# A change to a kernel

A Trainium2 kernel in Tile. Each change is traced through the code before it is run; then its result is given, and at the end why.

## The reference

~~~python
import numpy as np
import jax
import jax.numpy as jnp
def _softmax(x, axis=-1):
    return jax.nn.softmax(x, axis=axis)
def _gelu(x):
    return jax.nn.gelu(x, approximate=True)
def _silu(x):
    return jax.nn.silu(x)
def _sigmoid(x):
    return jax.nn.sigmoid(x)
def _layernorm(x, axis=-1, eps=1e-05):
    m = jnp.mean(x, axis=axis, keepdims=True)
    v = jnp.var(x, axis=axis, keepdims=True)
    return (x - m) / jnp.sqrt(v + eps)
def _scatter_add(tgt, idx, src, axis=0):
    return tgt.at[idx].add(src)
def _segment_sum(src, seg, n):
    return jax.ops.segment_sum(src, seg, n)
kernel_name = 'mk_gnn_resnorm_d1_gnn_r8_91c47e'
def setup_inputs(seed: int=0):
    np.random.seed(seed)
    _w = jnp.asarray
    def _rec_inputs():
        import jax
        import jax.numpy as jnp
        _gk = jax.random.key(seed)
        x = -0.000202 + 1 * jax.random.normal(jax.random.fold_in(_gk, 1), (6250, 128), jnp.float32)
        _s = jax.random.randint(jax.random.fold_in(_gk, 2), (50000,), 0, 6250, jnp.int32)
        _d = jax.random.randint(jax.random.fold_in(_gk, 3), (50000,), 0, 6250, jnp.int32)
        _loop = jnp.arange(6250, dtype=jnp.int32)
        src = jnp.concatenate([_s, _d, _loop])
        dst = jnp.concatenate([_d, _s, _loop])
        _o = jnp.argsort(dst, stable=True)
        src = src[_o]
        dst = dst[_o]
        edge_attr_64 = 4.13306e-05 + 1.00011 * jax.random.normal(jax.random.fold_in(_gk, 11), (106250, 64), jnp.float32)
        edge_weight = jax.random.uniform(jax.random.fold_in(_gk, 13), (106250,), jnp.float32, 0.0, 999.999)
        node_vec = jax.random.uniform(jax.random.fold_in(_gk, 14), (6250,), jnp.float32, 0.0, 999.994)
        return (x, src, dst, edge_attr_64, edge_weight, node_vec)
    x, src, dst, edge_attr_64, edge_weight, node_vec = _rec_inputs()
    def _L0_gnn_setup():
        import math
        import jax, jax.numpy as jnp
        import numpy as np
        N, E, D, MSG, TDIM, H = (6250, 125000, 128, 64, 32, 2)
        ED = MSG + TDIM
        def _transformer_conv(h, edge_attr, src, dst, Wq, bq, Wk, bk, Wv, bv, We, Ws, bs):
            n = h.shape[0]
            C = Wq.shape[1] // H
            q = (h @ Wq + bq).reshape(n, H, C)
            k = (h @ Wk + bk).reshape(n, H, C)
            v = (h @ Wv + bv).reshape(n, H, C)
            e = (edge_attr @ We).reshape(-1, H, C)
            kj = k[src] + e
            alpha = jnp.einsum('ehc,ehc->eh', q[dst], kj) / jnp.sqrt(jnp.asarray(C, h.dtype))
            amax = jax.lax.stop_gradient(jax.ops.segment_max(alpha, dst, num_segments=n))
            ex = jnp.exp(alpha - amax[dst])
            den = jax.ops.segment_sum(ex, dst, num_segments=n)
            a = ex / den[dst]
            out = jax.ops.segment_sum((v[src] + e) * a[:, :, None], dst, num_segments=n)
            return out.reshape(n, H * C) + h @ Ws + bs
        key = jax.random.key(seed)
        ks = jax.random.split(key, 32)
        f32 = jnp.float32
        nrm = lambda k, shp, s=1.0: jax.random.normal(k, shp, f32) * s
        x = nrm(ks[0], (N, D))
        last_update = jax.random.uniform(ks[1], (N,), f32, 0.0, 1000.0)
        edge_index = jax.random.randint(ks[2], (2, E), 0, N, dtype=jnp.int32)
        t = jax.random.uniform(ks[3], (E,), f32, 0.0, 1000.0)
        msg = nrm(ks[4], (E, MSG))
        s_in = 1.0 / math.sqrt(D)
        s_ed = 1.0 / math.sqrt(ED)
        def conv_params(kbase):
            kk = jax.random.split(kbase, 9)
            return dict(Wq=nrm(kk[0], (D, D), s_in), bq=jnp.zeros((D,), f32), Wk=nrm(kk[1], (D, D), s_in), bk=jnp.zeros((D,), f32), Wv=nrm(kk[2], (D, D), s_in), bv=jnp.zeros((D,), f32), We=nrm(kk[3], (ED, D), s_ed), Ws=nrm(kk[4], (D, D), s_in), bs=jnp.zeros((D,), f32))
        p1 = conv_params(ks[5])
        p2 = conv_params(ks[6])
        inp = {'x': x, 'last_update': last_update, 'edge_index': edge_index, 't': t, 'msg': msg, 'time_w': nrm(ks[7], (TDIM,)), 'time_b': nrm(ks[8], (TDIM,), 0.1), 'bn_g': jnp.ones((D,), f32), 'bn_b': jnp.zeros((D,), f32)}
        for name, p in (('1', p1), ('2', p2)):
            for k2, v2 in p.items():
                inp[k2 + name] = v2
        return inp
    _L0_gnn_all = _L0_gnn_setup()
    _L0_gnn_in = {k: v for k, v in _L0_gnn_all.items() if k in ('time_w', 'time_b', 'Wq1', 'bq1', 'Wk1', 'bk1', 'Wv1', 'bv1', 'We1', 'Ws1', 'bs1', 'Wq2', 'bq2', 'Wk2', 'bk2', 'Wv2', 'bv2', 'We2', 'Ws2', 'bs2', 'bn_g', 'bn_b')}
    del _L0_gnn_all
    return {'x': x, 'src': src, 'dst': dst, 'edge_attr_64': edge_attr_64, 'edge_weight': edge_weight, 'node_vec': node_vec, 'L0_gnn_time_w': _L0_gnn_in['time_w'], 'L0_gnn_time_b': _L0_gnn_in['time_b'], 'L0_gnn_Wq1': _L0_gnn_in['Wq1'], 'L0_gnn_bq1': _L0_gnn_in['bq1'], 'L0_gnn_Wk1': _L0_gnn_in['Wk1'], 'L0_gnn_bk1': _L0_gnn_in['bk1'], 'L0_gnn_Wv1': _L0_gnn_in['Wv1'], 'L0_gnn_bv1': _L0_gnn_in['bv1'], 'L0_gnn_We1': _L0_gnn_in['We1'], 'L0_gnn_Ws1': _L0_gnn_in['Ws1'], 'L0_gnn_bs1': _L0_gnn_in['bs1'], 'L0_gnn_Wq2': _L0_gnn_in['Wq2'], 'L0_gnn_bq2': _L0_gnn_in['bq2'], 'L0_gnn_Wk2': _L0_gnn_in['Wk2'], 'L0_gnn_bk2': _L0_gnn_in['bk2'], 'L0_gnn_Wv2': _L0_gnn_in['Wv2'], 'L0_gnn_bv2': _L0_gnn_in['bv2'], 'L0_gnn_We2': _L0_gnn_in['We2'], 'L0_gnn_Ws2': _L0_gnn_in['Ws2'], 'L0_gnn_bs2': _L0_gnn_in['bs2'], 'L0_gnn_bn_g': _L0_gnn_in['bn_g'], 'L0_gnn_bn_b': _L0_gnn_in['bn_b']}
def reference(x, src, dst, edge_attr_64, edge_weight, node_vec, L0_gnn_time_w, L0_gnn_time_b, L0_gnn_Wq1, L0_gnn_bq1, L0_gnn_Wk1, L0_gnn_bk1, L0_gnn_Wv1, L0_gnn_bv1, L0_gnn_We1, L0_gnn_Ws1, L0_gnn_bs1, L0_gnn_Wq2, L0_gnn_bq2, L0_gnn_Wk2, L0_gnn_bk2, L0_gnn_Wv2, L0_gnn_bv2, L0_gnn_We2, L0_gnn_Ws2, L0_gnn_bs2, L0_gnn_bn_g, L0_gnn_bn_b):
    import jax
    import jax.numpy as jnp
    def _L0_gnn_ref(x, last_update, edge_index, t, msg, time_w, time_b, Wq1, bq1, Wk1, bk1, Wv1, bv1, We1, Ws1, bs1, Wq2, bq2, Wk2, bk2, Wv2, bv2, We2, Ws2, bs2, bn_g, bn_b):
        import math
        import jax, jax.numpy as jnp
        import numpy as np
        N, E, D, MSG, TDIM, H = (6250, 125000, 128, 64, 32, 2)
        ED = MSG + TDIM
        def _transformer_conv(h, edge_attr, src, dst, Wq, bq, Wk, bk, Wv, bv, We, Ws, bs):
            n = h.shape[0]
            C = Wq.shape[1] // H
            q = (h @ Wq + bq).reshape(n, H, C)
            k = (h @ Wk + bk).reshape(n, H, C)
            v = (h @ Wv + bv).reshape(n, H, C)
            e = (edge_attr @ We).reshape(-1, H, C)
            kj = k[src] + e
            alpha = jnp.einsum('ehc,ehc->eh', q[dst], kj) / jnp.sqrt(jnp.asarray(C, h.dtype))
            amax = jax.lax.stop_gradient(jax.ops.segment_max(alpha, dst, num_segments=n))
            ex = jnp.exp(alpha - amax[dst])
            den = jax.ops.segment_sum(ex, dst, num_segments=n)
            a = ex / den[dst]
            out = jax.ops.segment_sum((v[src] + e) * a[:, :, None], dst, num_segments=n)
            return out.reshape(n, H * C) + h @ Ws + bs
        src, dst = (edge_index[0], edge_index[1])
        rel_t = last_update[src] - t
        rel_t_enc = jnp.cos(rel_t[:, None] * time_w[None, :] + time_b)
        edge_attr = jnp.concatenate([rel_t_enc, msg], axis=-1)
        h = _transformer_conv(x, edge_attr, src, dst, Wq1, bq1, Wk1, bk1, Wv1, bv1, We1, Ws1, bs1)
        mu = h.mean(axis=0)
        var = ((h - mu) ** 2).mean(axis=0)
        h = (h - mu) / jnp.sqrt(var + 1e-05) * bn_g + bn_b
        h = jax.nn.relu(h)
        return _transformer_conv(h, edge_attr, src, dst, Wq2, bq2, Wk2, bk2, Wv2, bv2, We2, Ws2, bs2)
    edge_index = jnp.stack([src, dst])
    x = _layernorm(x + _L0_gnn_ref(x, node_vec, edge_index, edge_weight, edge_attr_64, L0_gnn_time_w, L0_gnn_time_b, L0_gnn_Wq1, L0_gnn_bq1, L0_gnn_Wk1, L0_gnn_bk1, L0_gnn_Wv1, L0_gnn_bv1, L0_gnn_We1, L0_gnn_Ws1, L0_gnn_bs1, L0_gnn_Wq2, L0_gnn_bq2, L0_gnn_Wk2, L0_gnn_bk2, L0_gnn_Wv2, L0_gnn_bv2, L0_gnn_We2, L0_gnn_Ws2, L0_gnn_bs2, L0_gnn_bn_g, L0_gnn_bn_b), axis=-1)
    return x
~~~

## The kernel

This version passes the check below. Parts that the changes do not touch are left out, as marked.

~~~python
from contextlib import ExitStack
import concourse.bass as bass
import concourse.tile as tile
from concourse import mybir
from concourse._compat import with_exitstack
F32 = mybir.dt.float32
I32 = mybir.dt.int32
AF = mybir.ActivationFunctionType
OP = mybir.AluOpType
AX = mybir.AxisListType
P = 128
D = 128
H = 2
C = D // H
# ... lines 15 to 17 left out
GT = 4
GE = GT * P
# ... lines 20 to 34 left out
T = 8
CE = T * P
NN = P // H
NC = 105
EW = ED + 1
MID = P // 2 - 1
BITS = 8
EC = ED + 2 * BITS
# ... lines 43 to 50 stand in the diff
    nc = tc.nc
    N = x.shape[0]
    E = src.shape[0]
    NB = -(-N // P)
    NP = NB * P
    NF = N // P
    NR = N - NF * P
    EP = next(p for p in range(P, 0, -1) if E % p == 0)
    EC = E // EP
    G = E // GE + NB
    const = ctx.enter_context(tc.tile_pool(name="const", bufs=1))
    dram = ctx.enter_context(tc.tile_pool(name="dram", bufs=1, space=bass.MemoryType.DRAM))
# ... lines 63 to 71 left out
    nc.gpsimd.iota(jp, pattern=[[1, P]], base=0, channel_multiplier=-1)
    ident = const.tile([P, P], F32, name="ident")
    nc.vector.tensor_scalar(ident, jp, 0.0, None, op0=OP.is_equal)
    before = const.tile([P, P], F32, name="before")
    nc.vector.tensor_scalar(before, jp, 0.0, None, op0=OP.is_gt)
    ones = const.tile([P, P], F32, name="ones")
    nc.vector.memset(ones, 1.0)
    row = const.tile([P, 1], F32, name="row")
    nc.gpsimd.iota(row, pattern=[[0, 1]], base=0, channel_multiplier=1, allow_small_or_imprecise_dtypes=True)
# ... lines 81 to 84 left out
        nc.sync.dma_start(t, bass.AP(tensor=ap.tensor, offset=ap.offset, ap=[[0, P], [1, n]]))
# ... lines 86 to 146 left out
    with tc.tile_pool(name="ow", bufs=2) as ow, tc.tile_pool(name="ops", bufs=1, space=bass.MemoryType.PSUM) as ops:
# ... lines 148 to 168 left out
        nc.gpsimd.iota(gi, pattern=[[1, G]], base=0, channel_multiplier=0, allow_small_or_imprecise_dtypes=True)
# ... lines 170 to 173 left out
        rows = const.tile([P, G], I32, name="rows")
        nc.vector.tensor_scalar(rows, blk, float(P), row, op0=OP.mult, op1=OP.add)
# ... lines 176 to 194 left out
    def project(c, b0, n, hT, kv_d, qt_d, work, psum):
        wq, bqs, wkvs, bkvs, _ = wt[c]
# ... lines 197 to 212 left out
    with tc.tile_pool(name="pw", bufs=2) as pw, tc.tile_pool(name="pps", bufs=2, space=bass.MemoryType.PSUM) as pps:
        for b0 in range(0, NB, 4):
            n = min(4, NB - b0)
            pt = pps.tile([P, GE], F32, name="pt")
# ... lines 217 to 223 left out
    with tc.tile_pool(name="rw", bufs=3) as rwp:
# ... lines 225 to 238 left out
    srcs = const.tile([P, G, GT], I32, name="srcs")
# ... lines 240 to 337 left out
                keep = work.tile([P, H], F32, name="keep")
# ... lines 339 to 345 left out
                    pp = p_pt.tile([P, GT, P], F32, name="pp")
                    for t in range(GT):
                        nc.tensor.transpose(pp[:, t, :], s[:, h, t * P:(t + 1) * P], ident)
                    pt = work.tile([P, GT, P], F32, name="pt")
# ... lines 350 to 374 left out
    with ExitStack() as bs:
        one = bs.enter_context(tc.tile_pool(name="bn1", bufs=1))
        pw = bs.enter_context(tc.tile_pool(name="bnw", bufs=2))
        pps = bs.enter_context(tc.tile_pool(name="bnp", bufs=2, space=bass.MemoryType.PSUM))
        hT = one.tile([P, NP], F32, name="hT")
        for b0 in range(0, NB, 4):
# ... lines 381 to 384 left out
            pt = pps.tile([P, GE], F32, name="pt")
# ... lines 386 to 391 left out
        nc.vector.tensor_scalar(hT, hT, mu, None, op0=OP.subtract)
# ... lines 393 to 398 left out
        scale = one.tile([P, 1], F32, name="scale")
        nc.vector.reciprocal(scale, std)
        nc.vector.tensor_mul(scale, scale, bng)
        for b0 in range(0, NB, 4):
# ... lines 403 to 407 left out
    with tc.tile_pool(name="ln", bufs=2) as ln:
        nb = 7
        for b0 in range(0, NB, nb):
# ... lines 411 to 428 left out
            full = min(n, NF - b0)
# ... lines 430 to 435 left out
def load_features(nc, pl, mw, x, node_vec):
    N = x.shape[0]
    NF = N // P
    NR = N - NF * P
    xall = pl.xall = pl.hT[:, :NF * D].rearrange("p (b d) -> p b d", d=D)
    pl.cuts = list(zip(range(0, NF, 12), [*range(12, NF, 12), NF]))
    for b0, b1 in pl.cuts:
# ... lines 443 to 450 left out
def pass_features(nc, pl, mw, dram, N):
    NF = pl.xall.shape[1]
    pl.xv_d = dram.tile([N, 1 + D], F32, name="xv_d")
    rows = mw.tile([P, NF, 1 + D], F32, name="fxrows", bufs=1)
    nc.vector.tensor_copy(rows[:, :, 0], pl.times)
    to = pl.xv_d[:NF * P, :].rearrange("(p b) d -> p b d", b=NF)
    for i, (b0, b1) in enumerate(pl.cuts):
# ... lines 458 to 462 left out
def room(nc, pl, const, c, w, brief=None):
# ... lines 464 to 468 left out
    pl.raw[c] = (wq, wk, web, bq, bk)
    pl.web[c] = web
    pl.ws[c] = ws
# ... lines 472 to 480 left out
    nc.sync.dma_start(t, bass.AP(tensor=ap.tensor, offset=ap.offset, ap=[[0, P], [1, n]]))
    return t
def load_others(nc, pl, const, conv2, bn_g, bn_b):
    for i, (to, ap) in enumerate(pl.later):
# ... lines 485 to 487 left out
    pl.bs2 = broadcast(nc, const, "fbs2", conv2["bs"], D)
    yield
    pl.bng = load_column(nc.sync, const, "fbng", bn_g)
    pl.bnb = load_column(nc.sync, const, "fbnb", bn_b)
    yield
def matrices(nc, pl, c, const, bank, brief=None):
    wq, wk, web, bq, bk = pl.raw[c]
    turned = []
    for i, w in enumerate((wq, wk, web)):
        pt = bank()
# ... lines 498 to 508 left out
    for i, kt in enumerate((wkt, wett)):
        for h in range(H):
# ... lines 511 to 515 left out
            pb = bank()
# ... lines 517 to 523 left out
def codes(nc, pl, const, mw, bank):
# ... lines 525 to 530 left out
    pt = bank()
    nc.tensor.transpose(pt, cn, pl.ident)
    pl.code = const.tile([P, P], F32, name="fcode")
    nc.vector.tensor_copy(pl.code, pt)
def tables(nc, pl, c, fT, b0, work, bank):
    o = work.tile([P, GE, H, 3 - c], F32, name="fo", tag="fo", bufs=1)
    for i, (a, b) in enumerate(pl.mats[c]):
        pg = bank()
        nc.tensor.matmul(pg, a, fT, start=True, stop=True)
        if i == 2 * H:
            nc.scalar.activation(o[:, :, :, 2], pg[:, :, None].to_broadcast([P, GE, H]), AF.Identity, bias=b)
        elif i < H:
            nc.scalar.activation(o[:, :, i, 0], pg, AF.Identity, bias=b)
        else:
            nc.vector.scalar_tensor_tensor(
                o[:, :, i - H, 1].rearrange("p (b n) -> p b n", n=P), pg.rearrange("p (b n) -> p b n", n=P), b,
# ... lines 547 to 552 stand in the diff
    NF = xall.shape[1]
    nc.vector.memset(xT[:, N:], 0.0)
    lanes = xT[:, :NF * P].rearrange("d (p b) -> d b p", b=NF)
    for b0 in range(0, NF, 4):
        n = min(4, NF - b0)
        px = mp.tile([P, 4, P], F32, name="fpx")
        for i in range(n):
            nc.tensor.transpose(px[:, i], xall[:, b0 + i], pl.ident)
# ... lines 561 to 567 left out
def ordered(ctx: ExitStack, tc: tile.TileContext, pl, x, dst, edge_attr_64, conv2, bn_g, bn_b, out):
    nc = tc.nc
    N = x.shape[0]
    E = dst.shape[0]
    NP = pl.NP
    hT = pl.hT
    ident, wv, web, tw, tb = pl.ident, pl.wv, pl.web, pl.tw, pl.tb
    const = ctx.enter_context(tc.tile_pool(name="fconst", bufs=1))
    dram = ctx.enter_context(tc.tile_pool(name="fdram", bufs=1, space=bass.MemoryType.DRAM))
    h_d = dram.tile([N, D], F32, name="h_d")
    hn_d = dram.tile([N, D], F32, name="hn_d")
    at_round = [0]
    stats = const.tile([P, -(-N // GE), 6], F32, name="fstats")
    res_d = dram.tile([NP, D], F32, name="res_d")
# ... lines 582 to 587 stand in the diff
    merged = const.tile([P, 2, 3 * NN, H], F32, name="fmerged")
# ... lines 589 to 598 stand in the diff
        work = cs.enter_context(tc.tile_pool(name=f"fwork{c}", bufs=2))
        small = cs.enter_context(tc.tile_pool(name=f"fsmall{c}", bufs=3))
        lnp = cs.enter_context(tc.tile_pool(name="fln", bufs=2)) if c else None
        p_tr = cs.enter_context(tc.tile_pool(name=f"fp_tr{c}", bufs=3, space=bass.MemoryType.PSUM))
        p_s = cs.enter_context(tc.tile_pool(name=f"fp_s{c}", bufs=3, space=bass.MemoryType.PSUM))
        p_a = cs.enter_context(tc.tile_pool(name=f"fp_a{c}", bufs=1, space=bass.MemoryType.PSUM))
        p_o = cs.enter_context(tc.tile_pool(name=f"fp_o{c}", bufs=1, space=bass.MemoryType.PSUM))
        pl.bank = lambda: p_tr.tile([P, GE], F32, name="fpg", tag="tr")
        together = mybir.DependencyInfo(mybir.DependencyClass.Sync, mybir.DependencyReason.DATA)
        ets = [pl.xT[:EC, i * CE:(i + 1) * CE] for i in range(AHEAD + 2)]
        ch = {}
        norm = [None] * 5
        lot = []
# ... lines 612 to 617 stand in the diff
                tc.add_manual_dep(dma.ins, after.ins.name, together, reason="transfers of a round are issued together")
        def hold(to, ap):
            if holding[0]:
                held.append((to, ap))
            else:
                send(to, ap)
        def transfers(k, after=None):
            for to, ap in held:
                send(to, ap, after)
                after = None
            held.clear()
            if not on(k):
                return
            s = plan(k)
            lo, hi = first(k)
            if k % LOT == 0:
                n = min(LOT, NC - k)
                lot[:] = [nc.sync.alloc_register(name=f"at{c}_{k}_{i}") for i in range(2 * n)]
                nc.sync.load(lot, pl.starts[0:1, 2 * k:2 * (k + n)])
            s.nb = nc.sync.snap(lot[2 * (k % LOT)], min_val=lo, max_val=hi)
            s.edge = load.tile([P, T * (MSG + TD)], F32, name="fedge", bufs=4)
            s.msg = s.edge[:, :T * MSG].rearrange("p (t d) -> p t d", d=MSG)
            s.z = s.edge[:, T * MSG:].rearrange("p (t d) -> p t d", d=TD)
            if c:
                send(s.edge, edge_d[k], after)
# ... lines 643 to 655 stand in the diff
            return ch[k]
# ... lines 657 to 670 stand in the diff
        def on(j):
            return 0 <= j < NC
        def gather(step):
            k, t = queue.pop(0)
            row = nc.gpsimd.indirect_dma_start(
                out=ch[k].f[:, t, (1 if c else 0):1 + D], out_offset=None,
                in_=(h_d if k < RAW else hn_d) if c else pl.xv_d,
                in_offset=bass.IndirectOffsetOnAxis(ap=pl.srcs[:, t, k:k + 1], axis=0))
            if step is not None:
                tc.add_manual_dep(row.ins, step.ins.name, together, reason="gathers keep to the pace of the chunks")
            ch[k].rows.append(row)
        def mark(k):
            nc.vector.memset(ch[k].f[:, :, D + EW:1 + D + EW], 1.0)
        def fetch_whole(k):
# ... lines 685 to 690 stand in the diff
        shape = [P, T, TD]
        turned = []
        def encode(k):
            s = ch[k]
            assert len(s.rows) == T
            arg = work.tile(shape, F32, name="farg")
            rel = work.tile([P, T], F32, name="frel")
# ... lines 698 to 708 left out
        def settle(k):
            s = ch[k]
            nc.vector.tensor_copy(s.f[:, :, 1 + D + TD:D + EW], s.msg)
        def place():
            for k in turned:
                encoded(k)
                hold(edge_d[k], ch[k].edge)
            turned.clear()
        def turn_in(k, u):
            s = ch[k]
            if u == 0:
# ... lines 720 to 726 stand in the diff
                turn = nc.tensor.transpose(px[:, t * P:(t + 1) * P], s.f[:, u * 4 + t, 1:1 + D], ident)
                for row in s.rows if k < NC - 1 else ():
                    tc.add_manual_dep(turn.ins, row.ins.name, together, reason="all rows of a chunk are awaited at once")
                s.rows = []
            tick(turn, u == 1)
            if c and k < RAW:
                nc.scalar.activation(s.ft[:, u * GE:(u + 1) * GE], px, AF.Relu, bias=pl.shift, scale=pl.scale)
            else:
                copy(s.ft[:, u * GE:(u + 1) * GE], px)
            if c:
                return
            pe = p_tr.tile([P, GE], F32, name="fpe", tag="tr")
            for t in range(4):
                turn = nc.tensor.transpose(pe[:EC, t * P:(t + 1) * P], s.f[:, u * 4 + t, 1 + D:], ident)
            tick(turn, True)
            copy(s.et[:, u * GE:(u + 1) * GE], pe[:EC])
            if u:
                hold(et_d[k], s.et)
        def score(k, u):
            s = ch[k]
            if u == 0:
                s.ps = []
            ps = p_s.tile([P, GE], F32, name="fps")
            s.ps.append(ps)
            w = slice(u * GE, (u + 1) * GE)
            tick(nc.tensor.matmul(ps, s.tab[:, :, 0], s.ft[:, w], start=True, stop=False))
            tick(nc.tensor.matmul(ps, s.tab[:EC, :, 1], s.et[:, w], start=False, stop=True), True)
        def lowest(k):
            s = ch[k]
            low = small.tile([P, 2], F32, name="flow")
            for u in range(2):
                nc.vector.tensor_reduce(low[:, u:u + 1], s.ps[u], AX.X, OP.min)
            s.bias = small.tile([P, 1], F32, name="fm")
            nc.vector.tensor_scalar(s.bias, low[:, 0:1], HIGHEST, low[:, 1:2], op0=OP.min, op1=OP.min)
# ... lines 761 to 765 left out
        def turn_weights(k):
            s = ch[k]
            s.pt = work.tile([P, CE], F32, name="fpt")
            for u in range(2):
                pp = p_tr.tile([P, GE], F32, name="fppt", tag="tr")
# ... lines 771 to 774 left out
                last = nc.scalar.copy(s.pt[:, u * GE:(u + 1) * GE], pp)
# ... lines 776 to 793 left out
        def normalise(k):
            rows = ch[k].f[:, :, 1:1 + D]
# ... lines 796 to 815 left out
        def apply(k):
# ... lines 817 to 828 left out
            for h in range(H):
                r = slice(h * C, (h + 1) * C)
                nc.tensor.matmul(po[:NN, 0, r], at[:, 0, :, h], wv[c][:, r], start=True, stop=False)
                last = nc.tensor.matmul(po[:NN, 0, r], at[:, 1, :, h], web[c][:, r], start=False, stop=True)
# ... lines 833 to 872 left out
        def store(j, at, rows, scale):
            o = small.tile([NN, D], F32, name="fout", bufs=5)
            nc.scalar.activation(o, rows, AF.Copy, scale=scale)
            hold(out[bass.ds(at, NN), :] if j < NC - 1 else out[N - NN:N, :], o)
        def pull(gen, n):
            for _ in range(n):
                next(gen, None)
        def encoded(k):
            nc.vector.tensor_copy(ch[k].f[:, :, 1 + D:1 + D + TD], ch[k].z)
# ... lines 882 to 887 stand in the diff
            turn_weights(b)
            place()
            score(y, 1)
            lowest(y)
            finish_turn(a)
            turn_in(z, 0)
            weigh(y)
            turn_in(z, 1)
# ... lines 896 to 908 left out
            apply(b)
            finish(b)
            gather_sums(z, lambda: finish_turn(y))
            apply(y)
# ... lines 913 to 926 stand in the diff
            score(y, 0)
            turn_weights(b)
            score(y, 1)
            lowest(y)
            finish_turn(a)
            turn_in(z, 0)
# ... lines 933 to 958 left out
            apply(z)
            close()
            stores()
            finish(z)
# ... lines 963 to 969 stand in the diff
                if c == 0:
                    if on(k + AHEAD):
                        fetch(k + AHEAD)
                    if k == -3:
# ... lines 974 to 992 stand in the diff
                if on(k + 1):
# ... lines 994 to 1001 stand in the diff
                    turn_in(k + 1, 1)
                if on(k - 2):
                    apply(k - 2)
                if on(k + 2):
                    settle(k + 2)
                if c == 0 and on(k + 2):
                    encode(k + 2)
                if on(k - 1):
# ... lines 1010 to 1016 stand in the diff
                    regs = [nc.vector.alloc_register(name=f"end{i}") for i in range(2)]
                    nc.vector.load(regs, pl.nbs[0:1, ENDS:NC])
                    ends[:] = [nc.vector.snap(r, min_val=first(ENDS + i)[0], max_val=first(ENDS + i)[1])
                               for i, r in enumerate(regs)]
                if c and on(k):
                    if k < RAW:
                        normalise(k)
                    encoded(k)
                if c and on(k + ahead):
# ... lines 1026 to 1032 left out
    NT = NP // GE
    with tc.tile_pool(name="fpw", bufs=2) as pw:
        with tc.tile_pool(name="ftp", bufs=3, space=bass.MemoryType.PSUM) as mp, tc.manual_schedule():
            turn_features(nc, pl, mp, N)
        def pass_rows(b0):
            r0 = b0 * GE
            n = min(GE, N - r0)
            rows = turned_rows(b0)
            nc.vector.bn_stats(stats[:, b0], hT[:, r0:r0 + n])
# ... lines 1042 to 1077 stand in the diff
                yield from pass_rows(b0)
        with tc.manual_schedule():
            conv(0, rest())
            moments = const.tile([P, 2], F32, name="fmom")
            nc.vector.bn_aggr(moments, stats)
# ... lines 1083 to 1085 left out
            scale = pl.scale = const.tile([P, 1], F32, name="fscale")
            nc.vector.reciprocal(scale, std)
            nc.vector.tensor_mul(scale, scale, pl.bng)
            shift = pl.shift = const.tile([P, 1], F32, name="fshift")
            nc.vector.tensor_mul(shift, scale, moments[:, 0:1])
            nc.vector.tensor_sub(shift, pl.bnb, shift)
            def residual(b0):
                r0 = b0 * GE
                xr = pw.tile([P, 4, D], F32, name="fxr", tag="rows", bufs=3)
                n = min(GE, N - r0)
                full = n // P
                if full:
                    nc.scalar.dma_start(xr[:, :full], x[r0:r0 + full * P, :].rearrange("(b p) d -> p b d", p=P))
                if full < 4:
                    nc.vector.memset(xr[:, full:], 0.0)
                    nc.scalar.dma_start(xr[:n - full * P, full], x[r0 + full * P:N, :])
                yield
                pg = pl.bank().rearrange("p (b d) -> p b d", d=D)
                for i in range(4):
                    nc.tensor.matmul(pg[:, i], hT[:, r0 + i * P:r0 + (i + 1) * P], pl.ws[1], start=True, stop=True)
                nc.vector.tensor_add(xr, xr, pg)
                nc.vector.tensor_add(xr, xr, pl.bs2[:, None, :].to_broadcast([P, 4, D]))
                nc.scalar.dma_start(res_d[r0:r0 + GE, :].rearrange("(b p) d -> p b d", p=P), xr)
            def block(b0):
                res = residual(b0)
                next(res)
                yield from tables(nc, pl, 1, hT[:, b0 * GE:(b0 + 1) * GE], b0, pw, lambda: pl.bank())
                next(res, None)
                yield
# ... lines 1115 to 1143 stand in the diff
    nc = tc.nc
    N = x.shape[0]
    E = src.shape[0]
    step = -(-E // NC)
    keep = ctx.enter_context(tc.tile_pool(name="keep", bufs=1))
    made = ctx.enter_context(tc.tile_pool(name="made", bufs=1, space=bass.MemoryType.DRAM))
    nbs = keep.tile([1, NC], I32, name="nbs")
    starts = keep.tile([1, 2 * NC], I32, name="starts")
    oki = keep.tile([1, 1], I32, name="oki")
    got = Plan()
    with tc.tile_pool(name="plan", bufs=1) as pl, tc.tile_pool(name="planw", bufs=2) as mw, \
            tc.tile_pool(name="planp", bufs=2, space=bass.MemoryType.PSUM) as pp, tc.manual_schedule():
        R = NC - 1
        win = pl.tile([R, P], I32, name="win")
        for r0, r1 in ((0, R // 16 * 16), (R // 16 * 16, R)):
            nc.sync.dma_start(win[r0:r1], bass.AP(tensor=dst.tensor, offset=dst.offset + step * (r0 + 1) - MID,
                                                  ap=[[step, r1 - r0], [1, P]]))
        NP = got.NP = -(-(N + NN) // GE) * GE
        got.hT = keep.tile([P, NP], F32, name="fhT")
        nc.gpsimd.memset(got.hT[:, N:], 0.0)
        got.rest = keep.tile([P, 1 + D], F32, name="fxrest")
        got.raw, got.web, got.ws, got.mats = {}, {}, {}, ([], [])
        got.tab_d = [made.tile([P, NP, H, 3 - c], F32, name=f"tab{c}_d") for c in (0, 1)]
        x0 = pl.tile([P, GE // P, D], F32, name="fx0")
        for i, (to, ap) in enumerate(room(nc, got, keep, 0, conv1, pl)):
# ... lines 1169 to 1171 left out
        got.bs1 = load_column(nc.scalar, keep, "fbs1", conv1["bs"])
# ... lines 1173 to 1177 left out
        got.wv = [keep.tile([P, D], F32, name=f"fwv{c}") for c in (0, 1)]
        got.later = [*room(nc, got, keep, 1, conv2), (got.wv[1], conv2["Wv"])]
        jpp = pl.tile([P, P], I32, name="fjp")
        nc.gpsimd.iota(jpp, pattern=[[1, P]], base=0, channel_multiplier=-1)
        tau_i = pl.tile([P, 1], I32, name="tau_i")
        nc.gpsimd.iota(tau_i, pattern=[[0, 1]], base=step, channel_multiplier=step)
        lane_i = pl.tile([P, 1], I32, name="lane_i")
        nc.gpsimd.iota(lane_i, pattern=[[0, 1]], base=0, channel_multiplier=1)
        ident = got.ident = keep.tile([P, P], F32, name="fident")
        nc.vector.tensor_scalar(ident, jpp, 0.0, None, op0=OP.is_equal)
        nxt = pl.tile([P, NC], F32, name="nxt")
        nc.vector.tensor_scalar(nxt, jpp[:, :NC], 1.0, None, op0=OP.is_equal)
        ones = got.ones = keep.tile([P, P], F32, name="pones")
        nc.vector.memset(ones, 1.0)
        ends = pl.tile([1, 2, NC + 1], F32, name="ends")
        nc.vector.memset(ends[:, 0, NC:], float(N))
        nc.vector.memset(ends[:, 1, NC:], float(E))
        bitm = got.bitm = keep.tile([P, BITS], I32, name="fbitm")
        nc.gpsimd.memset(bitm[:, 0:1], 0)
# ... lines 1197 to 1202 stand in the diff
        cnt = pl.tile([R, 2], F32, name="cnt")
        for i, w in enumerate((slice(0, MID + 1), slice(MID, P))):
            nc.vector.tensor_scalar(eqw[:, w], winf[:, w], winf[:, MID:MID + 1], None, op0=OP.is_equal, op1=OP.add,
                                    accum_out=cnt[:, i:i + 1])
        edge = pl.tile([R, 2], F32, name="edge")
        nc.vector.tensor_scalar(edge[:, 0:1], cnt[:, 0:1], -1.0, 1.0, op0=OP.mult, op1=OP.add)
# ... lines 1209 to 1218 left out
        down_, up, node = (cut[:, i] for i in range(3))
# ... lines 1220 to 1234 left out
        NR = -(-NC // 16) * 16
# ... lines 1236 to 1243 left out
        for flat, dtype in ((src, I32), (dst, I32), (edge_weight, F32)):
            t = pl.tile([NR, T, P], dtype, name=f"rows{len(flats)}")
            nc.gpsimd.indirect_dma_start(
                out=t.rearrange("c t p -> c (t p)"), out_offset=None, in_=flat.rearrange("(e a) -> e a", a=1),
                in_offset=bass.IndirectOffsetOnAxis(ap=at[:NR], axis=0))
# ... lines 1249 to 1253 left out
        def bank():
            return pp.tile([P, P], F32, name="fpt")
        def wide():
            return pp.tile([P, GE], F32, name="fpx")
# ... lines 1258 to 1270 left out
        srcs = got.srcs = keep.tile([P, T, NC], I32, name="fsrcs")
        ew = got.ew = keep.tile([P, T, NC], F32, name="few")
        dsts = got.dsts = keep.tile([P, T, NC], I32, name="fdsts")
        def columns(t, to):
# ... lines 1275 to 1279 left out
            for t0 in range(0, T, 4):
                pt = pp.tile([P, 4, NC], F32, name="fpx")
# ... lines 1282 to 1284 left out
        for _ in matrices(nc, got, 0, keep, bank, pl):
            pass
        codes(nc, got, keep, mw, bank)
        pt = wide()
# ... lines 1289 to 1296 left out
        full = pl.tile([R, 2], F32, name="full")
# ... lines 1298 to 1308 left out
        for _ in first_table:
            pass
        columns(flats[0], srcs)
        for _ in passed:
            pass
        got.tw = broadcast(nc, keep, "ftw", time_w, TD)
        got.tb = broadcast(nc, keep, "ftb", time_b, TD)
        nc.sync.dma_start(got.wv[0], conv1["Wv"])
        pb = pp.tile([1, 1], F32, name="pb", tag="one", bufs=1)
# ... lines 1318 to 1324 left out
    got.nbs, got.starts = nbs, starts
# ... lines 1326 to 1352 left out
~~~

## The check

Each version is built for the chip and then run in the instruction-level simulator with its race detector on. The run must end, and the outputs must be finite and agree with the reference within bounds. A version can fail by a data race, a semaphore race, a deadlock, NaN or inf, wrong values, a read of memory that it has not written, or a refusal by the build. The simulator fills memory that was never written with NaN and refuses most reads of bytes that still belong to an earlier tile. Tile gives a tile its slot at its first write; tiles of one tag take their slots in the order in which the code first writes them, while other ready work may be reordered; a deadlock over slots is found when the kernel is built.

## Change 1, to the kernel above

~~~diff
--- before.py
+++ after.py
@@ -43,8 +43,12 @@
 FW = 1 + D + EC
 APART = 2.0 ** 120
 HIGHEST = 2.0 ** 119
-LG = 10
-STARTS = (*range(0, 91, LG), 96, 100, 103, 104)
+LG = 8
+STARTS = (*range(0, 97, LG), 100, 103, 104)
+LATE = 5
+EARLY = 2
+AHEAD = 4
+RAW = 6
 @with_exitstack
 def general(ctx: ExitStack, tc: tile.TileContext, x, src, dst, edge_attr_64, edge_weight, node_vec,
             time_w, time_b, conv1, conv2, bn_g, bn_b, out):
@@ -547,6 +551,7 @@
                 pl.code[:, None, :].to_broadcast([P, GE // P, P]), op0=OP.add, op1=OP.add)
         if i == len(pl.mats[c]) - 1:
             nc.scalar.dma_start(pl.tab_d[c][:, b0 * GE:(b0 + 1) * GE], o)
+            pl.table = o
         yield
 def turn_features(nc, pl, mp, N):
     xT, xall = pl.xT, pl.xall
@@ -582,6 +587,13 @@
     edge_d = dram.tile([NC, P, T * (MSG + TD)], F32, name="edge_d")
     et_d = dram.tile([NC, EC, CE], F32, name="et_d")
     xT = pl.xT = const.tile([P, NP], F32, name="fxT")
+    feat = ctx.enter_context(tc.tile_pool(name="ffeat", bufs=AHEAD + 2))
+    begun = {}
+    late, nlate = pl.late, pl.nlate
+    last = late // GE
+    split = late % GE // P
+    assert 0 < split and last == -(-N // GE) - 2
+    which = [xT[:, k * nlate * CE:(k + 1) * nlate * CE].rearrange("n (b e) -> n b e", e=CE) for k in range(EARLY)]
     def first(k):
         return max(0, N - NN * (NC - k)), min(N - 1 if k == NC - 1 else N - NN, NN * k)
     base = N - 2 * NN
@@ -589,10 +601,8 @@
     ENDS = NC - 2
     qpi = const.tile([P, 1], F32, name="qpi")
     nc.vector.memset(qpi, HALF_PI)
-    AHEAD = 4
-    RAW = 3
     LOT = 8
-    def conv(c, extra, first_blocks=None):
+    def conv(c, extra, start=None):
         ahead = AHEAD - c
         cs = ExitStack()
         load = cs.enter_context(tc.tile_pool(name=f"fload{c}", bufs=AHEAD + 2))
@@ -612,6 +622,7 @@
         cols = []
         ends = []
         done = []
+        upto = [RAW]
         def send(to, ap, after=None):
             dma = nc.sync.dma_start(to, ap)
             if after is not None:
@@ -643,13 +654,21 @@
             else:
                 sl = nc.sync.snap(lot[2 * (k % LOT) + 1], min_val=0, max_val=E - CE)
                 send(s.msg, edge_attr_64[bass.ds(sl, CE), :].rearrange("(p t) d -> p t d", t=T), after)
-            s.tab = load.tile([P, NN * H, 3 - c], F32, name="ftab")
-            nc.sync.dma_start(s.tab, pl.tab_d[c][:, bass.ds(s.nb, NN)].rearrange("p n h w -> p (n h) w"))
             if c:
                 s.et = ets[k % len(ets)]
+            if c and k < ahead:
+                return
+            load_table(s)
+            if c:
                 nc.sync.dma_start(s.et, et_d[k])
-                s.r = load.tile([NN, D], F32, name="fr", bufs=AHEAD + 3)
-                nc.sync.dma_start(s.r, res_d[bass.ds(s.nb, NN), :] if k < NC - 1 else res_d[N - NN:N, :])
+                load_root(k)
+        def load_table(s):
+            s.tab = load.tile([P, NN * H, 3 - c], F32, name="ftab", bufs=AHEAD + 2 - c)
+            nc.sync.dma_start(s.tab, pl.tab_d[c][:, bass.ds(s.nb, NN)].rearrange("p n h w -> p (n h) w"))
+        def load_root(k):
+            s = ch[k]
+            s.r = load.tile([NN, D], F32, name="fr", bufs=AHEAD + 2)
+            nc.sync.dma_start(s.r, res_d[bass.ds(s.nb, NN), :] if k < NC - 1 else res_d[N - NN:N, :])
         def plan(k):
             if k not in ch:
                 ch[k] = Plan()
@@ -657,14 +676,14 @@
         def fetch(k):
             s = plan(k)
             s.rows = []
-            s.f = f = load.tile([P, T, FW], F32, name="ff", bufs=ahead + 2 - c)
+            s.f = f = feat.tile([P, T, FW], F32, name="ff")
             if c == 0:
                 bits = small.tile([P, T, BITS], I32, name="fbits")
                 nc.vector.tensor_tensor(bits, pl.dsts[:, :, k:k + 1].to_broadcast([P, T, BITS]),
                                         pl.bitm[:, None, :].to_broadcast([P, T, BITS]), OP.bitwise_and)
                 nc.vector.tensor_scalar(f[:, :, D + EW:D + EW + BITS], bits, 0.0, None, op0=OP.is_equal)
                 nc.vector.tensor_copy(f[:, :, D + EW + BITS:], bits)
-        queue = [(k, t) for k in range(NC) for t in range(T)]
+        queue = [(k, t) for k in range(EARLY * c, NC) for t in range(T)]
         allowed = [-1, False]
         held = []
         holding = [False]
@@ -685,6 +704,24 @@
             fetch(k)
             for _ in range(T):
                 gather(None)
+        def begin():
+            for k in range(EARLY):
+                f = begun[k] = feat.tile([P, T, FW], F32, name="ff")
+                for t in range(T):
+                    nc.gpsimd.indirect_dma_start(
+                        out=f[:, t, 1:1 + D], out_offset=None, in_=h_d,
+                        in_offset=bass.IndirectOffsetOnAxis(ap=pl.srcs[:, t, k:k + 1], axis=0))
+        def complete(k):
+            f = ch[k].f
+            for u in range(2):
+                pg = pl.bank().rearrange("p (t d) -> p t d", d=D)
+                for i in range(4):
+                    t = u * 4 + i
+                    for b in range(nlate):
+                        nc.tensor.matmul(pg[:, i], which[k][:, b, t * P:(t + 1) * P], pl.last[b], start=b == 0,
+                                         stop=b == nlate - 1)
+                rows = f[:, u * 4:u * 4 + 4, 1:1 + D]
+                nc.vector.tensor_add(rows, rows, pg)
         def tick(step, extra=False):
             if queue and queue[0][0] <= allowed[0] and (allowed[1] or not extra):
                 gather(step)
@@ -720,7 +757,7 @@
                 s.ft = work.tile([P, CE], F32, name="fft")
                 if c == 0:
                     s.et = work.tile([EC, CE], F32, name="fet")
-            assert u or len(s.rows) == T
+            assert u or len(s.rows) == T or c and k < EARLY
             copy = nc.vector.tensor_copy if u and k == NC - 1 else nc.scalar.copy
             px = p_tr.tile([P, GE], F32, name="fpx", tag="tr")
             for t in range(4):
@@ -882,6 +919,10 @@
         def stores():
             while done:
                 store(*done.pop(0))
+        def store_some():
+            for _ in extra:
+                assert False
+            put_rows(h_d, last, turned_rows(last, 0, split), 0, split)
         def first_ends():
             a, b, y, z = range(NC - 4, NC)
             score(y, 0)
@@ -913,14 +954,14 @@
             divide(z)
             finish(y)
             finish_turn(z)
-            last = -(-N // GE) - 1
-            rows = [turned_rows(last - 1)]
+            rows = [turned_rows(last, split)]
             apply(z)
             finish(z)
-            rows.append(turned_rows(last))
-            for i, r in enumerate(rows):
-                put_rows(h_d, last - 1 + i, r, i)
-            for b0 in (last - 1, last):
+            rows.append(turned_rows(last + 1))
+            pl.last = [rows[i // 4][:, i % 4] for i in range(split, split + nlate)]
+            put_rows(h_d, last, rows[0], split)
+            put_rows(h_d, last + 1, rows[1], other=True)
+            for b0 in (last, last + 1):
                 nc.vector.bn_stats(stats[:, b0], hT[:, b0 * GE:min(N, (b0 + 1) * GE)])
         def second_ends():
             a, b, y, z = range(NC - 4, NC)
@@ -963,7 +1004,29 @@
             close()
             stores()
         with cs, tc.manual_schedule():
-            for k in range(-ahead, ENDS):
+            if c:
+                for k in range(EARLY):
+                    s = plan(k)
+                    s.f, s.rows = begun[k], []
+                for k in range(ahead):
+                    transfers(k)
+                for k in range(EARLY, RAW):
+                    fetch_whole(k)
+                complete(0)
+                for k in range(ahead):
+                    nc.sync.dma_start(ch[k].et, et_d[k])
+                start(0)
+                ch[0].tab = pl.table[:, :NN].rearrange("p n h w -> p (n h) w")
+                settle(0)
+                for k in range(ahead):
+                    mark(k)
+                turn_in(0, 0)
+                turn_in(0, 1)
+                start(1)
+                settle(1)
+                for k in range(1, ahead):
+                    load_table(ch[k])
+            for k in range(0 if c else -ahead, ENDS):
                 holding[0] = 0 <= k < ENDS - 1
                 if k < 0:
                     transfers(k + ahead)
@@ -974,19 +1037,25 @@
                         for _ in range(2 * T):
                             gather(None)
                     allowed[:] = k + 3, k < 4
-                elif k < 0:
-                    fetch_whole(k + ahead)
-                    if k == -ahead:
-                        first_blocks()
                 if on(k):
                     score(k, 0)
+                if c and k == 0:
+                    score(0, 1)
+                    lowest(0)
+                    complete(1)
+                    start(2)
+                    for j in range(ahead):
+                        load_root(j)
                 after = turn_weights(k - 1) if on(k - 1) else None
                 place()
+                if c == 0 and k == ENDS - 1:
+                    assert not queue
+                    store_some()
+                    begin()
                 if k >= 0:
                     transfers(k + ahead, after)
-                if on(k):
+                if on(k) and (k or not c):
                     score(k, 1)
-                if on(k):
                     lowest(k)
                 if on(k - 2):
                     finish_turn(k - 2)
@@ -994,8 +1063,9 @@
                     turn_in(k + 1, 0)
                 if on(k - 1):
                     gather_sums(k - 1)
-                if c and k >= 0 and on(k + ahead):
-                    fetch_whole(k + ahead)
+                while c and k >= ahead and upto[0] < min(NC, k + AHEAD + 2):
+                    fetch_whole(upto[0])
+                    upto[0] += 1
                 if on(k):
                     weigh(k)
                 if on(k + 1):
@@ -1010,7 +1080,9 @@
                     divide(k - 1)
                 if k >= 0:
                     at_round[0] = k
-                    pull(extra, 2 if k < 4 or k > 96 else 1)
+                    pull(extra, 2 if k < 4 or k > (96 if c else 80) else 1)
+                if c and k < 3:
+                    start(3 + k)
                 if on(k - 2):
                     finish(k - 2)
                 if c and k == NC - LOT:
@@ -1042,36 +1114,60 @@
             yield
             put_rows(h_d, b0, rows)
             yield
-        def turned_rows(b0):
+        def turned_rows(b0, i0=0, i1=GE // P):
             r0 = b0 * GE
-            n = -(-min(GE, N - r0) // P)
+            i1 = min(i1, -(-min(GE, N - r0) // P))
             pt = pl.bank().rearrange("p (b d) -> p b d", d=P)
-            for i in range(n):
+            for i in range(i0, i1):
                 nc.tensor.transpose(pt[:, i], hT[:, r0 + i * P:r0 + (i + 1) * P], ident)
             rows = pw.tile([P, GE // P, P], F32, name="fhr", tag="rows", bufs=3)
-            nc.vector.tensor_copy(rows[:, :n], pt[:, :n])
+            nc.vector.tensor_copy(rows[:, i0:i1], pt[:, i0:i1])
             return rows
-        def put_rows(to, b0, rows, other=False):
+        def put_rows(to, b0, rows, i0=0, i1=GE // P, other=False):
             r0 = b0 * GE
             n = min(GE, N - r0)
             full = n // P
-            if full:
-                nc.sync.dma_start(to[r0:r0 + full * P, :].rearrange("(b p) d -> p b d", p=P), rows[:, :full])
-            left = n - full * P
+            whole = min(full, i1)
+            if whole > i0:
+                nc.sync.dma_start(to[r0 + i0 * P:r0 + whole * P, :].rearrange("(b p) d -> p b d", p=P), rows[:, i0:whole])
+            left = n - full * P if full < i1 else 0
             for a, b in ((0, left // 16 * 16), (left // 16 * 16, left)):
                 if a < b:
                     (nc.scalar if other and a else nc.sync).dma_start(to[r0 + full * P + a:r0 + full * P + b, :], rows[a:b, full])
+        def clear_late():
+            rows = pw.tile([P, GE // P, P], F32, name="fhr", tag="rows", bufs=3)
+            nc.vector.memset(rows, 0.0)
+            put_rows(h_d, last, rows, split)
+            put_rows(h_d, last + 1, rows)
+        def find_late():
+            for k in range(EARLY):
+                node = pw.tile([P, T], F32, name="fnode", bufs=1)
+                nc.vector.tensor_copy(node, pl.srcs[:, :, k])
+                for u in range(2):
+                    diag = pw.tile([P, GE // P, P], F32, name="fhr", tag="rows", bufs=3)
+                    for i in range(GE // P):
+                        j = u * (GE // P) + i
+                        nc.vector.tensor_scalar(diag[:, i], ident, node[:, j:j + 1], None, op0=OP.mult)
+                    yield
+                    pg = pl.bank()
+                    nc.tensor.matmul(pg, pl.ones, diag.rearrange("p b n -> p (b n)"), start=True, stop=True)
+                    for b in range(nlate):
+                        nc.vector.tensor_scalar(which[k][:, b, u * GE:(u + 1) * GE], pg, pl.ids[:, b:b + 1], None,
+                                                op0=OP.is_equal)
+                    yield
         def rest():
             def second():
                 yield from load_others(nc, pl, const, conv2, bn_g, bn_b)
                 yield from matrices(nc, pl, 1, const, lambda: pl.bank()[:, :P])
             others = second()
+            clear_late()
             for b0 in range(1, NT):
                 yield from tables(nc, pl, 0, xT[:, b0 * GE:(b0 + 1) * GE], b0, pw, lambda: pl.bank())
                 for _ in range(2):
                     next(others, None)
                     yield
             yield from others
+            yield from find_late()
             for b0 in range(-(-N // GE) - 2):
                 while at_round[0] < 3 + max(k for k in range(NC) if first(k)[0] < (b0 + 1) * GE):
                     yield
@@ -1115,29 +1211,37 @@
             def relu(b0):
                 r = slice(b0 * GE, (b0 + 1) * GE)
                 nc.scalar.activation(hT[:, r], hT[:, r], AF.Relu, bias=shift, scale=scale)
-            def first_blocks():
-                for b0 in range(1, NT):
-                    relu(b0)
-                for b0 in range(-(-N // GE)):
-                    put_rows(hn_d, b0, turned_rows(b0))
-            with tc.tile_pool(name="fpp2", bufs=3, space=bass.MemoryType.PSUM) as pp, tc.manual_schedule():
-                pl.bank = lambda: pp.tile([P, GE], F32, name="fpg")
-                relu(0)
-                for _ in block(0):
-                    pass
-                diag = const.tile([P, 2, P], F32, name="fdiag")
-                spread = pl.spread = const.tile([P, 2, P], F32, name="fspread")
-                pb = pp.tile([P, 2, P], F32, name="fpb", bufs=1)
-                for i, col in enumerate((scale, shift)):
-                    nc.vector.tensor_scalar(diag[:, i], ident, col, None, op0=OP.mult)
-                    nc.tensor.matmul(pb[:, i], pl.ones, diag[:, i], start=True, stop=True)
-                nc.vector.tensor_copy(spread, pb)
+            def start(i):
+                if i == 0:
+                    relu(0)
+                    for _ in tables(nc, pl, 1, hT[:, :GE], 0, pw, lambda: pl.bank()):
+                        pass
+                elif i == 1:
+                    diag = pw.tile([P, 2, P], F32, name="fdiag", tag="rows", bufs=3)
+                    spread = pl.spread = const.tile([P, 2, P], F32, name="fspread")
+                    pb = pl.bank().rearrange("p (i n) -> p i n", n=P)
+                    for j, col in enumerate((scale, shift)):
+                        nc.vector.tensor_scalar(diag[:, j], ident, col, None, op0=OP.mult)
+                        nc.tensor.matmul(pb[:, j], pl.ones, diag[:, j], start=True, stop=True)
+                    nc.vector.tensor_copy(spread, pb[:, :2])
+                    for b0 in cuts[0][1:]:
+                        relu(b0)
+                elif i == 2:
+                    for _ in residual(0):
+                        pass
+                else:
+                    for b0 in cuts[i - 3]:
+                        put_rows(hn_d, b0, turned_rows(b0))
+                    for b0 in cuts[i - 2] if i < 5 else ():
+                        relu(b0)
             def rest():
                 for b0 in range(1, NT):
                     yield from block(b0)
                     yield
                     yield
-            conv(1, rest(), first_blocks)
+            nb_ = -(-N // GE)
+            cuts = [range(i * nb_ // 3, (i + 1) * nb_ // 3) for i in range(3)]
+            conv(1, rest(), start)
 @with_exitstack
 def tile_gnn_resnorm(ctx: ExitStack, tc: tile.TileContext, x, src, dst, edge_attr_64, edge_weight, node_vec,
                      time_w, time_b, conv1, conv2, bn_g, bn_b, out):
@@ -1197,6 +1301,11 @@
         for i in range(1, BITS):
             nc.gpsimd.memset(bitm[:, i:i + 1], 1 << (i - 1))
         got.lanes = lane_i
+        got.late = (N - NN * LATE) // P * P
+        got.nlate = -(-(N - got.late) // P)
+        got.ids = keep.tile([P, got.nlate], F32, name="fids")
+        nc.gpsimd.iota(got.ids, pattern=[[P, got.nlate]], base=got.late, channel_multiplier=1,
+                       allow_small_or_imprecise_dtypes=True)
         winf = pl.tile([R, P], F32, name="winf")
         nc.vector.tensor_copy(winf, win)
         eqw = pl.tile([R, P], F32, name="eqw")
~~~

### Trace

**Step 1. The hunks in order.**
- Constants: `LG` 10→8, a new `STARTS`, `LATE=5`, `EARLY=2`, `AHEAD=4`, `RAW` 3→6.
- `tables`: keeps its last `o` as `pl.table` (tag `fo`, one slot).
- `ordered`: pool `ffeat` with 6 slots; `which`, views of `xT`.
- `transfers`: `load_table`, `load_root`; `ftab` 6/5 slots, `fr` 6.
- `fetch`: `ff` moves to `feat`; the conv 1 queue starts at chunk 2.
- `begin`, `complete`: early gathers, then a one-hot matmul for late rows.
- `turn_in`: looser assert.
- `store_some`, `first_ends`: last blocks written in parts; `pl.last`.
- Conv prologue, round 0, `fetch_whole` pacing, `pull` counts, `start(3+k)`.
- `turned_rows`/`put_rows` with ranges; `clear_late`, `find_late`.
- `start(i)` replaces `first_blocks`; tile `ids`.

**Step 2. Constants.** N=6250, so late = 5930//128·128 = 5888 and nlate = ceil(362/128) = 3. last = 11, split = 256/128 = 2, and 13−2 = 11, so the assert holds. NP = 6656. `which` takes 2·3072 = 6144 columns of `xT`, which fits.

**Step 3. Is `which` correct?** `diag[p,i,n]` is `ident·node`, so the matmul with `pl.ones` puts the source of edge (n, j) at column i·128+n on every partition. `is_equal` against `ids` (5888 + 128b + partition, exact in F32) gives the one-hot. `complete` uses slice `t * P:(t + 1) * P` as the stationary operand, so its output partition is the edge, matching `f[:, t]`. Each column group finishes before the next one's `start`. The PSUM rules let a later start clear bits but not data, so finished columns survive.

**Step 4. Do the `xT` views collide?** `find_late` runs after all conv 0 tables have read `xT`. `ets[0..2]` cover columns 0–3071, which is `which[0]`; their DMAs follow `complete(0)`. `ets[3]` starts at 3072 and is first written by `transfers(3)` in round 0, after `complete(1)`. Both are accesses of one tile, so the order is tracked.

**Step 5. Are late rows zero for `begin`?** `clear_late` writes 5888–6143 through `put_rows(h_d, last, rows, split)`, and 6144–6249 as 96+10 rows. `begin` gathers, then `first_ends` writes the real rows, a tracked write after read. Below 5888, `store_some` writes block 11's first two tiles at round 102. Chunk 100 starts no lower than 6250−320 = 5930, and `finish(99)` ran in round 101. The bodies that write `hT` are left out; the existing rule `at_round >= 3 + k` says the same timing suffices.

**Step 6. Is `extra` exhausted, given `assert False`?** Each table yields 5 times plus 2, over 12 blocks: 84. `find_late` yields 8, reaching 92. Pulls are 8 by round 3 and 85 by round 80, then two a round, so 92 falls in round 84. The eleven `pass_rows` yield 22. Block 10 needs k≤95, so it waits for round 98. Rounds 85–97 give 26 pulls for the 20 of blocks 0–9; round 98 does block 10. Rounds 99–101 leave slack. The yields inside `load_others` and `matrices` are partly left out; 24 slots plus about 6 spare cover them.

**Step 7. Slots of `ff`.** `begin` creates tiles 105 and 106 at round 102. They reuse space of chunks 99 and 100, whose `gather_sums` ran by round 101. Conv 1 holds 0, 1 and 2–5, six tiles. At round 3 `fetch_whole` makes 6, 7, 8 after `gather_sums(2)`, so 0–2 are done. Later rounds fetch k+5 after `gather_sums(k-1)`. Chunk 6 is the first to read `hn_d`; all its blocks are put by `start(3..5)` in rounds 0–2.

**Step 8. Columns of early chunks.** Gathers write 1:129, `settle` the message, `mark` the one, `encoded` the time part. The prologue settles 0 and 1, and round 0 settles 2. `mark` covers 0–2, and the left-out tail presumably continues from `k + ahead`. `pl.spread` is made by `start(1)`, before `normalise(0)`.

**Step 9. Table of chunk 0.** `first(0)` is (0,0), so nb = 0 and `pl.table[:, :NN]` is right. Both scores of chunk 0 precede the first pull, where `block(1)` refills `fo`. Chunk 8 needs block 1 at round 5; that table is done by pull 4, in round 1. `load_root` follows `residual(0)`.

**Step 10. `ftab`, `fr`.** Conv 1 has chunks k..k+3 of `tab` live, four of five. `fr` lives from k−2 to k+3, six of six, if `finish` is the last reader; its body is left out.

**Step 11. Tag `rows`, three slots.** `pl.last` holds two tiles and `fdiag` takes the third; `residual(0)` comes after `complete(1)`. In round 0 `block(1)` writes `xr` and keeps it until round 2, while `start(3)` makes four `fhr`. Would the third `fhr` wait on `xr`? Under strict rotation it would, and the `tensor_add` that frees `xr` comes later on VectorE: a deadlock. But slots come from a free pool, so the `fhr` tiles alternate over the other two slots, each freed by its own store DMA. No cycle forms.

**Step 12. Relu order.** `start(1)` does blocks 1–3, `start(3)` puts 0–3 and relus 4–7, `start(4)` puts 4–7 and relus 8–12, `start(5)` puts the rest. Block 4's table comes at pull 22, well after.

**Step 13. Unwritten reads.** `turned_rows(last, split)` fills slices 2–3 and only these are stored or used. Block 12 fills slice 0; its `hT` columns beyond N are zero, so no NaN enters `complete`.

**Step 14. Space.** FW = 241, so `ff` is 7712 B. Conv 1 grows by two of them, less 1024 B of `ftab`, 512 of `fr` and 1024 of `fdiag`, among others. Conv 0 keeps six as before and also has `fet` (8192 B) and a larger `ftab` that conv 1 lacks. The full total cannot be formed. PSUM stays at 3+3+1+1 = 8 banks.

**Step 15. Weighing.** No certain fault appears. The riskiest new access is the early gather of `h_d` while late rows are missing; `clear_late` and `nc.vector.tensor_add(rows, rows, pg)` close it. Residual risks are the held `rows` slot, conv 1 space, and the unseen uses of `STARTS`. The forecast is a pass.

Verdict before the run: it passes the check (chance of passing: 75 in 100).

### Result

The version passed the check. It also gave the right result on a Trainium2 chip.

## Why change 1 passed

A near version produced NaN or inf:

~~~text
NonfiniteError: res_d_396 has 8192 nan elements, 100%
~~~

From that version to this one:

~~~diff
--- before.py
+++ after.py
@@ -658,5 +658,4 @@
                 s.et = ets[k % len(ets)]
             if c and k < ahead:
-                nc.sync.dma_start(s.et, et_d[k])
                 return
             load_table(s)
@@ -1007,12 +1006,14 @@
         with cs, tc.manual_schedule():
             if c:
-                for k in range(ahead):
-                    transfers(k)
                 for k in range(EARLY):
                     s = plan(k)
                     s.f, s.rows = begun[k], []
+                for k in range(ahead):
+                    transfers(k)
                 for k in range(EARLY, RAW):
                     fetch_whole(k)
                 complete(0)
+                for k in range(ahead):
+                    nc.sync.dma_start(ch[k].et, et_d[k])
                 start(0)
                 ch[0].tab = pl.table[:, :NN].rearrange("p n h w -> p (n h) w")
@@ -1039,4 +1040,11 @@
                 if on(k):
                     score(k, 0)
+                if c and k == 0:
+                    score(0, 1)
+                    lowest(0)
+                    complete(1)
+                    start(2)
+                    for j in range(ahead):
+                        load_root(j)
                 after = turn_weights(k - 1) if on(k - 1) else None
                 place()
@@ -1047,10 +1055,7 @@
                 if k >= 0:
                     transfers(k + ahead, after)
-                if on(k):
+                if on(k) and (k or not c):
                     score(k, 1)
-                if on(k):
                     lowest(k)
-                if c and 0 < k + 1 < EARLY:
-                    complete(k + 1)
                 if on(k - 2):
                     finish_turn(k - 2)
@@ -1078,8 +1083,5 @@
                     pull(extra, 2 if k < 4 or k > (96 if c else 80) else 1)
                 if c and k < 3:
-                    start(2 + k)
-                    if k == 0:
-                        for j in range(ahead):
-                            load_root(j)
+                    start(3 + k)
                 if on(k - 2):
                     finish(k - 2)
@@ -1225,11 +1227,11 @@
                     for b0 in cuts[0][1:]:
                         relu(b0)
+                elif i == 2:
+                    for _ in residual(0):
+                        pass
                 else:
-                    if i == 2:
-                        for _ in residual(0):
-                            pass
-                    for b0 in cuts[i - 2]:
+                    for b0 in cuts[i - 3]:
                         put_rows(hn_d, b0, turned_rows(b0))
-                    for b0 in cuts[i - 1] if i < 4 else ():
+                    for b0 in cuts[i - 2] if i < 5 else ():
                         relu(b0)
             def rest():
~~~

Why it holds: conv 1 reads `res_d` through `load_root`, and rows 0 to 511 are written only by `residual(0)`, which runs in `start(2)`. Round 0 reaches `load_root` twice: in `for j in range(ahead):` for chunks 0 to 2, and inside `transfers(k + ahead, after)` for chunk 3. This version calls `start(2)` before both, so the tracked write precedes each read.

The near version called `start(2 + k)` late in round 0, after `transfers(3)`. Its loop for chunks 0 to 2 already stood behind `start(2)`; chunk 3's load did not. `first(3)` is (0, 192), so that load takes 64 rows from block 0 of `res_d`, all unwritten. 64 × 128 = 8192 elements, 100% NaN, is exactly what the message gives. The chunk is not named, but chunk 3's load is the only one that the near version issues before `start(2)`.

The deciding rule comes from the code and the check's fill: dependency tracking orders a read behind writes already issued, and in the simulator an F32 read of a DRAM scratch tensor issued before any write of those rows meets the NaN fill and stops the run with the `NonfiniteError` shown. Later blocks keep ahead: chunk 8 is the first that can reach row 512, loaded in round 5, and `block(1)` issues its `res_d` store at pull 5, in round 2.

The trace in hindsight. The forecast was right. The deciding step is 9, "`load_root` follows `residual(0)`", but it is one clause. It does not mention the load inside `transfers(3)`, the one the near version got wrong, nor when `res_d` of block 1 is stored. The trace ranked the early gather of `h_d` as riskiest instead.

Steps 5, 6, 8 and 10 leaned on left-out bodies (`finish`, the yields of `load_others` and `matrices`, the later `mark`). Step 14 could not form the total. Step 11 rested on slots coming from a free pool. The pass settles that the build finds space and no slot deadlock, that `assert False` is not reached, and that the columns are filled. The chip run also gave right values.

To carry over. When a change moves the first write of a DRAM scratch tensor into a software-pipelined loop, list every issue of its loads, the prefetch inside the round included, and check that the write is issued before each.
